# A change to a kernel

A Trainium2 kernel in raw Bass. Each change is traced through the code before it is run; then its result is given, and at the end why.

## The kernel

This version passes the check below. Parts that the changes do not touch are left out, as marked.

~~~python
from contextlib import ExitStack
import concourse.bass as bass
from concourse import mybir
ALU = mybir.AluOpType
ACT = mybir.ActivationFunctionType
AX = mybir.AxisListType
F32 = mybir.dt.float32
F32R = mybir.dt.float32r
F16 = mybir.dt.float16
BF16 = mybir.dt.bfloat16
P = 128
EPS = 1e-5
HEADS = 16
MAX_AHEAD = 4
LAG = 3
DMA = 16
def at_least(eng, sem, value):
    if isinstance(value, int) and value <= 0:
        return
    eng.wait_ge(sem, value)
def xattn_ffn(nc, x, ctx, norm_g, norm_b, tnorm_g, tnorm_b, Wq, bq, Wk, bk, Wv, bv,
              U1, V1, b1, U2, V2, b2, out):
    B, T, D = x.shape
    N, L = ctx.shape[1], ctx.shape[2]
    HD = D // HEADS
    RANK, F = V1.shape
    assert D == 512 and RANK == P and HD == 32
    DC, LC, FC = D // P, L // P, F // P
    TB = 512
    TT = TB // P
    BLOCKS = B * T // TB
    PER_B = T // TB
    G = HEADS // 4
    J = 4
    KS = 3 * HD + 2
    VW = HD + 1
    HALF = HEADS // 2
    SCALE = float(HD) ** -0.5
    xf = x.rearrange("b t d -> (b t) d")
    of = out.rearrange("b t d -> (b t) d")
    with ExitStack() as stack:
# ... lines 42 to 45 left out
        def sem(name):
            return stack.enter_context(nc.semaphore(name))
        wq = sb("wq", [P, 2, DC, D], F32R)
        u1 = sb("u1", [P, 2, DC, RANK], F32R)
        v1 = sb("v1", [P, 2, F], F32R)
        u2 = sb("u2", [P, 2, FC, RANK], F32R)
        v2 = sb("v2", [P, 2, D], F32R)
        bqs = sb("bqs", [P, DC])
        b1s = sb("b1s", [P, FC])
        q_bias = sb("q_bias", [P, DC])
        b2_all = sb("b2_all", [P, D])
# ... lines 57 to 60 left out
        xn = sb("xn", [P, TT, D])
        ytmp = sb("ytmp", [P, 2, D])
        y_half = [ytmp[:, tt // 2, D // 2 * (tt % 2):D // 2 * (tt % 2 + 1)] for tt in range(TT)]
        xt = sb("xt", [P, 2, DC, TB], F32R)
# ... lines 65 to 67 left out
        qs = sb("qs", [P, J, G, TB], F32R)
# ... lines 69 to 71 left out
        ks = sb("ks", [KS, J, G, N], F32R)
        kbd = sb("kbd", [P, G, J * N], F32R)
        vs = sb("vs", [N, HEADS, 3, VW], BF16)
        mv1 = sb("mv1", [P, TT, 2])
        ln1 = sb("ln1", [P, 6, TT])
        st2 = sb("st2", [P, TT, 2, 6])
        st1 = st2[:, :, 1, :]
# ... lines 79 to 84 left out
        pair = [psum(f"pair{i}") for i in range(2)]
        sc = [psum(f"sc{i}") for i in range(2)]
        dv = [psum(f"dv{i}") for i in range(4)]
        score_banks = [sc[0], pair[0], sc[1]]
        q_banks = [pair[1], pair[0], pair[1], dv[3]]
        hidden_banks = [sc[0], sc[1], pair[0]]
        t2_banks = [sc[0], sc[1], dv[0], dv[1]]
        t1_banks = [pair[0], sc[0], sc[1], pair[1]]
        k_dram = nc.dram_tensor("k_dram", (2, P, G, B, N), F32, kind="Internal").ap()
        v_dram = nc.dram_tensor("v_dram", (B, N, HEADS * 3 * VW), BF16, kind="Internal").ap()
        raw = pw[:, :, :].rearrange("p a f -> p (a f)").bitcast(F32)
        offset = [0]
        def stage(rows, cols, parts):
            a = raw[:, offset[0]:offset[0] + rows * cols].rearrange("p (c n) -> p c n", c=rows)
            offset[0] += rows * cols
            return a
        wq_raw = stage(DC, D, P)
        wk_raw = stage(LC, D, P)
        wv_raw = stage(LC, D, P)
        v2_raw = stage(1, D, P)
        u1_raw = stage(DC, RANK, P)
        u2_raw = stage(FC, RANK, P)
        v1_raw = x1[:, :, :].rearrange("p t d -> p (t d)")
        qflat = ql[:, :, :].rearrange("p g t -> p (g t)")
# ... lines 109 to 129 stand in the diff
        ph_done = sem("ph_done")
        pl_even = sem("pl_even"); pl_odd = sem("pl_odd")
        st1_part = sem("st1_part"); st1_done = sem("st1_done"); ln1_step = sem("ln1_step")
        norm1 = sem("norm1")
        rinv_done = sem("rinv_done"); x1_half = sem("x1_half"); x1_sum = sem("x1_sum"); tables_in = sem("tables_in")
        st2_part = sem("st2_part"); st2_done = sem("st2_done"); ln2_step = sem("ln2_step")
        norm2_act = sem("norm2_act"); norm2_dve = sem("norm2_dve"); x1_b2 = sem("x1_b2")
        h_hi = sem("h_hi"); h_even = sem("h_even"); h_odd = sem("h_odd")
        u2_done = sem("u2_done")
        m_red = sem("m_red"); m_hi = sem("m_hi"); m_lo = sem("m_lo")
        dve_waited = sem("dve_waited"); pool_waited = sem("pool_waited")
        LN1_STEPS, LN2_STEPS = 9, 6
# ... lines 142 to 147 stand in the diff
                if has_next:
                    p0 = PROLOGUE_PAIR + 14 * k
                    self.q = [p0, p0 + 1, p0 + 2, p0 + 7]
                    self.t2, self.pu1 = p0 + 3, p0 + 8
                    self.pu2 = p0 + 10 if has_x else p0 + 9
                    self.t1 = [p0 + 9, p0 + 11, p0 + 12, p0 + 13]
                    self.x_use = p0 - DC
# ... lines 155 to 159 left out
                self.v2 = d0 + 28 if has_next else d0 + 8
                self.sb, self.v1 = 32 * k, 32 * k + 16
# ... lines 162 to 171 left out
        T1_FIRST, Q_FIRST, T1_SECOND = 0, 4, 8
        block = stack.enter_context(nc.Block())
        @block.sync
        def _(sp):
            def tokens(ap, j):
                return ap[bass.ds(j * TB, TB), :].rearrange("(t p) d -> p t d", p=P)
            def load_keys(batch):
                for row, part in ((0, 0), (HD, 0), (2 * HD, 1)):
                    for j in range(J):
                        sp.dma_start(ks[row:row + HD, j].bitcast(F32),
                                     k_dram[part, HD * j:HD * (j + 1), :, bass.ds(batch, 1), :]
                                     .rearrange("d g b n -> d g (b n)")).then_inc(ks_in, DMA)
            def load_diagonal(batch):
                for j in range(J):
                    sp.dma_start(kbd[HD * j:HD * (j + 1), :, N * j:N * (j + 1)].bitcast(F32),
                                 k_dram[0, HD * j:HD * (j + 1), :, bass.ds(batch, 1), :]
                                 .rearrange("d g b n -> d g (b n)")).then_inc(kbd_in, DMA)
            def stack_q(a, b, low_in):
                for row, part, done in ((HD, ql, low_in), (0, qh, q_in), (2 * HD, qh, q_in)):
                    for j in range(J):
                        sp.dma_start(qs[row:row + HD, j, a:b].bitcast(F32),
                                     part[HD * j:HD * (j + 1), a:b].bitcast(F32)).then_inc(done, DMA)
            def stack_max():
                for part in range(2):
# ... lines 196 to 241 stand in the diff
                    load_diagonal((k + 1) // PER_B)
                    sp.wait_ge(sc_full, t.sb + HEADS)
                    load_keys((k + 1) // PER_B)
                    sp.wait_ge(dv_full, t.pv + 2 * TT)
                    sp.dma_start(vs[:].rearrange("n h i w -> n (h i w)"),
                                 v_dram[bass.ds((k + 1) // PER_B, 1)].rearrange("b n f -> (b n) f")
                                 ).then_inc(vs_in, DMA)
                    sp.wait_ge(pair_lo, t.q[1] + 1)
                    stack_q(0, G // 2, ql_in)
                if t.has_x:
                    sp.wait_ge(pair_full, t.t2 + DC)
                    sp.dma_start(xn[:], tokens(xf, k + 2)).then_inc(x_in, DMA)
                if t.has_next:
                    sp.wait_ge(pair_lo, t.q[G - 1] + 1)
                    stack_q(G // 2, G, ql_last_in)
                    sp.wait_ge(dv_free, t.mt + TT)
                    stack_max()
                sp.wait_ge(dv_free, t.v2 + TT)
# ... lines 260 to 263 left out
        def _(pe):
# ... lines 265 to 274 left out
            def turn_x(bank, c, tiles=range(TT)):
                for tt in tiles:
                    mm = pe.transpose(bank[:, P * tt:P * (tt + 1)], xn[:, tt, P * c:P * (c + 1)], ident[:])
                return mm
            def project_q(use, g, c, bank, x_use):
                if g == 0:
                    pe.wait_ge(pair_lo, x_use + c + 1)
                mm = three(bank[:], lambda i: wq[:, i, c, P * g:P * (g + 1)],
                           lambda i: xt[:, i, c, :], c == 0, c == DC - 1)
                if c == DC - 1:
                    mm.then_inc(pair_full, 1)
            def max_pass(use, s):
                g, tt = divmod(s, TT)
                bank = dv_bank(use + s, s)
                pe.matmul(bank[:, 0:J * N], qh[:, g, P * tt:P * (tt + 1)], kbd[:, g, :],
                          start=True, stop=True).then_inc(dv_full, 1)
            def turn_max(use, blk):
                pe.wait_ge(m_lo, blk + 1)
                at_least(pe, dv_free, use - 3)
                for tt in range(TT):
                    mm = pe.transpose(dv[0][0:2 * HEADS, P * tt:P * (tt + 1)], msp[:, tt, :], ident[:])
                mm.then_inc(dv_full, TT)
            def scores(t, h):
                g, j = divmod(h, J)
                if t.has_next and h < 3:
                    chunk = (None, 2, None)[h] if t is first else (1, 0, 2)[h]
                    if chunk is not None:
                        pe.wait_ge(pair_lo, t.x_use + chunk + 1)
# ... lines 303 to 311 stand in the diff
                          start=True, stop=True).then_inc(sc_full, 1)
            def weights_values(t, half, tt, h):
                o = dv[tt][:, VW * (h - HALF * half):VW * (h - HALF * half + 1)]
                w = [pw[0:N, i, TB * h + P * tt:TB * h + P * (tt + 1)] for i in range(2)]
                terms = [(0, 0), (0, 1), (0, 2), (1, 0), (1, 1)]
                for n, (i, v) in enumerate(terms):
                    mm = pe.matmul(o, w[i], vs[:, h, v, :], start=(n == 0), stop=(n == len(terms) - 1))
                return mm
            def weights_ready(t, h):
                pe.wait_ge(pl_odd if h % 2 else pl_even, HALF * t.k + h // 2 + 1)
            def output_rows(t, tt):
                if t.has_next and tt == TT - 1:
                    pe.wait_ge(dv_free, t.mt + TT)
                three(dv[(tt + 1) % TT][:], lambda i: mid[:, i, P * tt:P * (tt + 1)], lambda i: v2[:, i, :],
                      True, True).then_inc(dv_full, 1)
            pe.wait_ge(consts, 1)
            pe.wait_ge(setup_step, 1)
            for c in range(LC):
# ... lines 330 to 373 stand in the diff
                    scores(t, h)
                    if h < HALF:
                        if t.has_next and h % 2:
                            if h == 1:
                                pe.wait_ge(pair_lo, t.x_use + DC)
                            project_q(t.q[0], 0, h // 2, q_banks[0], t.x_use)
                    else:
# ... lines 381 to 385 left out
                        for tt in range(TT):
                            mm = weights_values(t, 0, tt, h - HALF)
                            if h == HEADS - 1:
                                mm.then_inc(dv_full, 1)
                if t.has_next:
                    pe.wait_ge(sc_done, t.sb + HEADS - 2)
                    for c in range(DC):
                        project_q(t.q[1], 1, c, q_banks[1], t.x_use)
                for tt in range(TT):
                    for h in range(HALF, HEADS):
# ... lines 396 to 399 left out
                        mm = weights_values(t, 1, tt, h)
                    mm.then_inc(dv_full, 1)
                if t.has_next:
                    pe.wait_ge(pair_lo, t.q[0] + 1)
                    for c in range(DC):
# ... lines 405 to 408 left out
                pe.wait_ge(sc_done, t.sb + HEADS)
                pe.wait_ge(dv_free, t.pv + TT + 2)
                pe.wait_ge(norm2_act, t.norm2)
                for c in range(DC):
                    turn_x(t2_banks[c], c, range(0, TT // 2))
                if t.has_next:
                    project_q(t.q[3], 3, 2, q_banks[3], t.x_use)
                pe.wait_ge(norm2_dve, t.norm2)
                for c in range(DC):
                    turn_x(t2_banks[c], c, range(TT // 2, TT)).then_inc(pair_full, 1)
# ... lines 419 to 425 stand in the diff
                mm.then_inc(pair_full, 1)
                if t.has_next:
                    pe.wait_ge(kbd_in, DMA * KBD_DMAS * (k + 2))
                    for s in range(MAX_AHEAD):
                        if s == 2:
                            pe.wait_ge(pair_lo, t.q[G - 1] + 1)
                        max_pass(t.sa, s)
                pe.wait_ge(pair_lo, t.pu1 + 1)
                for s in range(FC + LAG):
                    if s < FC:
                        if s >= 3:
                            pe.wait_ge(sc_done, t.v1 + s - 2)
                        three(hidden_banks[s % 3][:], lambda i: v1[:, i, P * s:P * (s + 1)], lambda i: mid[:, i, :],
                              True, True).then_inc(sc_full, 1)
                        if t.has_next and s + MAX_AHEAD < TT * G:
                            if s + MAX_AHEAD == (G - 1) * TT:
                                pe.wait_ge(pair_hi, t.q[G - 1] + 1)
                            max_pass(t.sa, s + MAX_AHEAD)
                    if s >= LAG:
# ... lines 445 to 448 left out
                        mm = three(acc[:], lambda i: u2[:, i, f, :], lambda i: x1t[:, i, f % 4, :],
                                   f == 0, f == FC - 1)
                        mm.then_inc(u2_done if f < FC - 1 else pair_full, 1)
                    if t.has_x and s == FC + LAG - 2:
                        pe.wait_ge(norm1, TT * (k + 3))
                        pe.wait_ge(sc_done, t.v1 + FC - 1)
                        turn_x(t1_banks[0], 0).then_inc(pair_full, 1)
                if t.has_next:
                    turn_max(t.mt, k + 1)
                if t.has_x:
                    for c in range(1, 3):
                        pe.wait_ge(sc_done, t.v1 + FC)
                        turn_x(t1_banks[c], c).then_inc(pair_full, 1)
                pe.wait_ge(pair_lo, t.pu2 + 1)
                for tt in range(TT):
                    output_rows(t, tt)
                    if t.has_x and tt == 0:
                        turn_x(t1_banks[DC - 1], DC - 1).then_inc(pair_full, 1)
            run(pe, body)
        @block.scalar
        def _(act):
            def high(use, bank, o, bias=None):
                act.wait_ge(pair_full, use + 1)
                if bias is None:
                    act.activation(o, bank[:], ACT.Copy).then_inc(pair_hi, 1)
                else:
                    act.activation(o, bank[:], ACT.Identity, bias=bias).then_inc(pair_hi, 1)
# ... lines 476 to 492 stand in the diff
            def body(t):
                k = t.k
                for h in range(HEADS):
                    act.wait_ge(sc_full, t.sb + h + 1)
                    at_least(act, pl_odd if h % 2 else pl_even, HALF * k + (h - 4) // 2 + 1)
                    ins = act.activation(pt[:, h % 4, :], score_banks[h % 3][0:N, :], ACT.Exp)
                    if h % 4 == 0:
# ... lines 500 to 506 stand in the diff
                    high(t.q[1], q_banks[1], qh[:, 1, :], q_bias[:, 1:2])
                act.wait_ge(ln2_step, LN2_STEPS * k + 4)
                for tt in range(2):
                    act.activation(xn[:, tt, :], x1[:, tt, :], ACT.Identity, bias=ln2[:, 3, tt:tt + 1],
                                   scale=ln2[:, 1, tt:tt + 1]).then_inc(norm2_act, 1)
                if t.has_next:
                    high(t.q[2], q_banks[2], qh[:, 2, :], q_bias[:, 2:3])
                for c in range(DC):
                    high(t.t2 + c, t2_banks[c], x1t[:, 0, c, :])
                if t.has_next:
                    high(t.q[3], q_banks[3], qh[:, 3, :], q_bias[:, 3:4])
                high(t.pu1, pair[0], mid[:, 0, :])
                if t.has_next:
                    act.wait_ge(ql_in, DMA * QL_DMAS * (k + 2))
# ... lines 521 to 527 stand in the diff
                                         bias=b1s[:, f:f + 1])
                    if f % 2 == 0:
                        ins = act.activation(x1t[:, 0, f % 4, :], hidden_banks[f % 3][:], ACT.Gelu_apprx_tanh,
                                             bias=b1s[:, f:f + 1])
                    ins.then_inc(sc_done, 1)
                    if t.has_x and f >= FC - TT:
# ... lines 534 to 541 stand in the diff
                if t.has_next:
                    load_table(ACT.Exp, 2 * k + 2)
                if t.has_x:
                    for c in range(1, DC):
                        high(t.t1[c], t1_banks[c], xt[:, 0, c, :])
            run(act, body)
        @block.vector
        def _(dve):
            def low(use, bank, o, hi, bias=None):
                dve.wait_ge(pair_hi, use + 1)
                if bias is None:
                    dve.tensor_tensor(o, bank[:], hi.bitcast(F32), ALU.subtract).then_inc(pair_lo, 1)
                else:
                    dve.scalar_tensor_tensor(out=o, in0=bank[:], scalar=bias, in1=hi.bitcast(F32),
                                             op0=ALU.add, op1=ALU.subtract).then_inc(pair_lo, 1)
            def stats(src, st, mv, part, done, n):
                for tt in range(TT):
                    ins = dve.bn_stats(st[:, tt, :], src[:, tt, :])
                ins.then_inc(part, 1)
                dve.wait_ge(part, n + 1)
                dve.nop().then_inc(dve_waited, 1)
                for tt in range(TT):
                    ins = dve.bn_aggr(mv[:, tt, :], st[:, tt, :])
                ins.then_inc(done, 1)
            def reduce_max(use, s):
                g, tt = divmod(s, TT)
                dve.wait_ge(dv_full, use + s + 1)
                o = mneg[:, tt, :].rearrange("p (j g) -> p j g", j=J)[:, :, g]
                dve.tensor_reduce(o, dv[s % 4][:, 0:J * N].rearrange("p (j n) -> p j n", j=J), AX.X, ALU.max,
                                  negate=True).then_inc(dv_free, 1)
            def split_max(blk, use):
                dve.wait_ge(dv_free, use)
                hi, lo = msp[:, :, 0:HEADS], msp[:, :, HEADS:2 * HEADS]
                dve.tensor_copy(hi.bitcast(F32R), mneg).then_inc(m_hi, 1)
                dve.wait_ge(m_hi, blk + 1)
                dve.tensor_tensor(lo.bitcast(F32R), mneg, hi, ALU.subtract).then_inc(m_lo, 1)
            def save_max(blk, use):
# ... lines 579 to 586 stand in the diff
            ins.then_inc(ctx_stats, 1)
            dve.wait_ge(ctx_stats, 1)
            for b in range(B):
                ins = dve.bn_aggr(mv2[0:N, b, :], st2[0:N, b, 0, :])
            ins.then_inc(ctx_stats, 1)
            dve.wait_ge(ctx_coef, 2)
            for b in range(B):
# ... lines 594 to 659 stand in the diff
                dve.wait_ge(dv_full, use + tt + 1)
                dve.tensor_tensor(x1[:, tt, :], dv[(tt + 1) % TT][:], x1[:, tt, :], ALU.add).then_inc(dv_free, 1)
            def divide(t, half, tt):
                bank = dv[tt][:, 0:HALF * VW].rearrange("p (h w) -> p h w", w=VW)
                u = TT * half + tt
                dve.wait_ge(dv_full, t.pv + u + 1)
                dve.reciprocal(rinv[:, tt % 2, :], bank[:, :, HD]).then_inc(rinv_done, 1)
                dve.wait_ge(rinv_done, 2 * TT * t.k + u + 1)
                dve.tensor_tensor(y_half[tt].rearrange("p (h d) -> p h d", d=HD), bank[:, :, 0:HD],
                                  rinv[:, tt % 2, :].unsqueeze(2).to_broadcast([P, HALF, HD]),
                                  ALU.mult).then_inc(dv_free, 1)
            def body(t):
                k = t.k
                for h in range(HEADS):
                    if h % 4:
                        dve.wait_ge(sc_done, t.sb + h + 1)
                        hi, lo = (pw[0:N, i, TB * h:TB * (h + 1)] for i in range(2))
                        dve.tensor_copy(hi, pt[:, h % 4, :]).then_inc(ph_done, 1)
                        if h % 2:
                            dve.wait_ge(ph_done, PH * k + 3 * (h // 4) + h % 4)
                            dve.tensor_tensor(lo, pt[:, h % 4, :], hi, ALU.subtract).then_inc(pl_odd, 1)
# ... lines 681 to 684 left out
                for tt in range(TT + 1):
# ... lines 686 to 691 left out
                    if tt:
                        done = tt - 1
                        dve.wait_ge(x1_sum, TT * k + done + 1)
                        ins = dve.bn_stats(st2[:, done, 1, :], x1[:, done, D // 2:D])
                        if done % 2:
# ... lines 697 to 699 left out
                            for i in (done - 1, done):
                                ins = dve.bn_aggr(mv2[:, i, :], st2[:, i, :, :])
# ... lines 702 to 716 left out
                for f in range(FC):
# ... lines 718 to 728 left out
                    if t.has_x:
                        if f == 1:
                            dve.wait_ge(x_in, DMA * (k + 3))
                        if 1 <= f < 1 + TT:
                            ins = dve.bn_stats(st1[:, f - 1, :], xn[:, f - 1, :])
                        if f == TT:
                            ins.then_inc(st1_part, 1)
                        if f == 1 + TT:
                            dve.wait_ge(st1_part, k + 3)
                            dve.nop().then_inc(dve_waited, 1)
                            for tt in range(TT):
                                ins = dve.bn_aggr(mv1[:, tt, :], st1[:, tt, :])
# ... lines 741 to 756 left out
        def _(pool):
            def coefficients1(n, part=None):
                mean, var = mv1[:, :, 0], mv1[:, :, 1]
                s = LN1_STEPS * n
                if part in (None, 0):
                    coefficients1_first(var, s)
                if part in (None, 1):
                    coefficients1_second(var, s)
                if part in (None, 2):
                    coefficients1_third(mean, s)
# ... lines 767 to 781 left out
            def coefficients1_third(mean, s):
# ... lines 783 to 789 left out
                pool.wait_ge(ln1_step, s + 9)
            def normalise(tt):
                pool.nop().then_inc(pool_waited, 1)
                pool.tensor_scalar(xn[:, tt, :], xn[:, tt, :], ln1[:, 4, tt:tt + 1], ln1[:, 5, tt:tt + 1],
                                   ALU.mult, ALU.add).then_inc(norm1, 1)
            def residual(t, half, tt):
                pool.wait_ge(dv_free, t.pv + TT * half + tt + 1)
                part = x1[:, tt, D // 2 * half:D // 2 * (half + 1)]
                pool.tensor_tensor(part, part, y_half[tt], ALU.add).then_inc(x1_sum if half else x1_half, 1)
            def coefficients2(t, half):
# ... lines 800 to 802 left out
                pool.nop().then_inc(pool_waited, 1)
                pool.tensor_scalar(ln2[:, 0, a:b], mv2[:, a:b, 1], EPS, 1.0, ALU.add, ALU.mult).then_inc(ln2_step, 1)
                pool.wait_ge(ln2_step, s + 1)
                pool.tensor_tensor(ln2[:, 1, a:b], ln2[:, 0, a:b], mhalf[:, a:b], ALU.pow).then_inc(ln2_step, 1)
                if half == 0:
                    pool.wait_ge(ln2_step, s + 2)
                    pool.tensor_tensor(ln2[:, 2, a:b], mv2[:, a:b, 0], ln2[:, 1, a:b], ALU.mult).then_inc(ln2_step, 1)
                    pool.wait_ge(ln2_step, s + 3)
                    pool.nop().then_inc(pool_waited, 1)
                    pool.tensor_scalar(ln2[:, 3, a:b], ln2[:, 2, a:b], -1.0, 0.0, ALU.mult,
                                       ALU.add).then_inc(ln2_step, 1)
            pool.memset(mhalf[:], -0.5)
            pool.memset(ident[:], 0.0).then_inc(const_step, 1)
# ... lines 816 to 844 stand in the diff
                    if h % 4:
                        pool.wait_ge(ph_done, PH * k + 3 * (h // 4) + h % 4)
                    else:
                        pool.wait_ge(sc_done, t.sb + h + 1)
                    hi, lo = (pw[0:N, i, TB * h:TB * (h + 1)] for i in range(2))
                    pool.tensor_tensor(lo, pt[:, h % 4, :], hi, ALU.subtract).then_inc(pl_even, 1)
# ... lines 851 to 858 left out
                for n in range(FC // 2):
                    f = 2 * n
                    pool.wait_ge(sc_done, t.v1 + f + 1)
                    pool.tensor_tensor(x1t[:, 1, f % 4, :], ql[:, f % 4, :], x1t[:, 0, f % 4, :].bitcast(F32),
                                       ALU.subtract).then_inc(h_even, 1)
                    if n in (0, 1, 2, 5):
                        tt = min(n, TT - 1)
                        if n == 0:
                            pool.wait_ge(norm2_act, t.norm2)
                            pool.wait_ge(norm2_dve, t.norm2)
                            if t is first:
                                pool.wait_ge(row_in, DMA * 2)
# ... lines 871 to 900 left out
~~~

## The check

Each version is built for the chip and then run in the instruction-level simulator with its race detector on. The run must end, and the outputs must be finite and agree with the reference within bounds. A version can fail by a data race, a semaphore race, a deadlock, NaN or inf, wrong values, a read of memory that it has not written, or a refusal by the build. The simulator fills memory that was never written with NaN and refuses most reads of bytes that still belong to an earlier tile.

## Change 1, to the kernel above

~~~diff
--- before.py
+++ after.py
@@ -109,21 +109,24 @@
         c_raw = qflat[0:N, 0:B * L].rearrange("p (b l) -> p b l", b=B)
         c_nrm = qflat[0:N, B * L:2 * B * L].rearrange("p (b l) -> p b l", b=B)
         c_t = ytmp[:, 1, 0:LC * B * N].rearrange("p (c n) -> p c n", c=LC)
+        other = raw[0:N, DC * D:DC * D + HEADS * 3 * VW // 2]
+        v_other = other.bitcast(BF16).rearrange("n (h i w) -> n h i w", h=HEADS, i=3)
+        vf = raw[0:N, DC * D + HEADS * 3 * VW // 2:DC * D + HEADS * 3 * VW // 2 + D]
         vecs = 2 * B * L
         ng, nb, tg, tb, bks = (qflat[:, vecs + 4 * i:vecs + 4 * i + n] for i, n in enumerate((DC, DC, LC, LC, DC)))
         kf = ytmp[:, 0, 0:B * N]
-        k_hl = [qs[:, g, 0:2, 0:B * N] for g in range(G)]
+        k_hl = qs[:, 0:G, 0:2, 0:B * N]
         bv_all = b2_all[0:N, :]
         x_in = sem("x_in"); x1_in = sem("x1_in"); out_done = sem("out_done")
-        ctx_in = sem("ctx_in"); vec_in = sem("vec_in"); row_in = sem("row_in")
-        wq_in = sem("wq_in"); wkv_in = sem("wkv_in"); v1_in = sem("v1_in"); ffn_in = sem("ffn_in")
-        k_saved = sem("k_saved"); v_saved = sem("v_saved")
+        ctx_in = sem("ctx_in"); kv_vec_in = sem("kv_vec_in"); vec_in = sem("vec_in"); row_in = sem("row_in")
+        wq_in = sem("wq_in"); wk_in = sem("wk_in"); wv_in = sem("wv_in"); v1_in = sem("v1_in"); ffn_in = sem("ffn_in")
+        k_saved = sem("k_saved"); v_saved = sem("v_saved"); v_other_saved = sem("v_other_saved")
         ks_in = sem("ks_in"); kbd_in = sem("kbd_in"); vs_in = sem("vs_in")
         q_in = sem("q_in"); ql_in = sem("ql_in"); ql_last_in = sem("ql_last_in"); m_in = sem("m_in")
         consts = sem("consts"); cleared = sem("cleared"); const_step = sem("const_step")
         setup_pe = sem("setup_pe"); setup_dve = sem("setup_dve"); setup_step = sem("setup_step")
         ctx_stats = sem("ctx_stats"); ctx_coef = sem("ctx_coef")
-        w_hi = sem("w_hi"); w_lo = sem("w_lo"); wq_hi = sem("wq_hi"); wq_lo = sem("wq_lo")
+        w_hi = sem("w_hi"); w_lo = sem("w_lo"); u2_lo = sem("u2_lo"); wq_hi = sem("wq_hi"); wq_lo = sem("wq_lo")
         pair_full = sem("pair_full"); pair_hi = sem("pair_hi"); pair_lo = sem("pair_lo")
         sc_full = sem("sc_full"); sc_done = sem("sc_done")
         dv_full = sem("dv_full"); dv_free = sem("dv_free")
@@ -142,6 +145,7 @@
         PH = HEADS - HEADS // 4
         PROLOGUE_PAIR, PROLOGUE_DV = 3 * 4, TT * G + TT
         Q_DMAS, QL_DMAS, K_DMAS, KBD_DMAS = 4 * J, J, 3 * J, J
+        Q_FIRST_DMAS = 2 * J
         class Turn:
             def __init__(self, k, has_next=True, has_x=True):
                 self.k, self.has_next, self.has_x = k, has_next, has_x
@@ -196,46 +200,54 @@
                     sp.dma_start(qs[3 * HD + part:3 * HD + part + 1].bitcast(F32)
                                  .rearrange("p j g t -> p (j g) t"),
                                  mrow[HEADS * part:HEADS * (part + 1), :]).then_inc(m_in, DMA)
+            sp.dma_start(c_raw, ctx.rearrange("b n l -> n b l")).then_inc(ctx_in, DMA)
+            for dst, src in ((tg, tnorm_g), (tb, tnorm_b), (bks, bk)):
+                sp.dma_start(dst, src).then_inc(kv_vec_in, DMA)
+            sp.dma_start(wk_raw, Wk.rearrange("(c p) n -> p c n", p=P)).then_inc(wk_in, DMA)
             sp.dma_start(xn[:], tokens(xf, 0)).then_inc(x_in, DMA)
-            sp.dma_start(c_raw, ctx.rearrange("b n l -> n b l")).then_inc(ctx_in, DMA)
-            for dst, src in ((ng, norm_g), (nb, norm_b), (tg, tnorm_g), (tb, tnorm_b), (bqs[:], bq),
-                             (bks, bk), (b1s[:], b1)):
+            for dst, src in ((ng, norm_g), (nb, norm_b), (bqs[:], bq), (b1s[:], b1)):
                 sp.dma_start(dst, src).then_inc(vec_in, DMA)
             sp.dma_start(wq_raw, Wq.rearrange("(c p) n -> p c n", p=P)).then_inc(wq_in, DMA)
-            sp.dma_start(wk_raw, Wk.rearrange("(c p) n -> p c n", p=P)).then_inc(wkv_in, DMA)
-            sp.dma_start(wv_raw, Wv.rearrange("(c p) n -> p c n", p=P)).then_inc(wkv_in, DMA)
+            sp.dma_start(wv_raw, Wv.rearrange("(c p) n -> p c n", p=P)).then_inc(wv_in, DMA)
             sp.dma_start(bv_all, bv.rearrange("(a d) -> a d", a=1).to_broadcast([N, D])).then_inc(row_in, DMA)
             sp.dma_start(u1_raw, U1.rearrange("(c p) n -> p c n", p=P)).then_inc(ffn_in, DMA)
             sp.dma_start(v2_raw[:, 0, :], V2).then_inc(ffn_in, DMA)
             sp.dma_start(u2_raw, U2.rearrange("(c p) n -> p c n", p=P)).then_inc(ffn_in, DMA)
             sp.dma_start(v1_raw, V1).then_inc(v1_in, DMA)
-            for g in range(G):
-                sp.wait_ge(setup_dve, LC + 1 + g + 1)
-                for part in range(2):
-                    sp.dma_start(k_dram[part, :, g].rearrange("p b n -> p (b n)"),
-                                 k_hl[g][:, part, :].bitcast(F32)).then_inc(k_saved, DMA)
+            sp.wait_ge(setup_dve, LC + G)
+            sp.wait_ge(cleared, 2)
+            for j in range(J):
+                sp.dma_start(kbd[HD * j:HD * (j + 1), :, N * j:N * (j + 1)].bitcast(F32),
+                             k_hl[HD * j:HD * (j + 1), :, 0, 0:N].bitcast(F32)).then_inc(kbd_in, DMA)
             sp.wait_ge(pair_full, T1_FIRST + DC)
             sp.dma_start(xn[:], tokens(xf, 1)).then_inc(x_in, DMA)
-            sp.wait_ge(k_saved, DMA * 2 * G)
-            sp.wait_ge(cleared, 2)
-            load_diagonal(0)
-            load_keys(0)
+            for row, part in ((0, 0), (HD, 0), (2 * HD, 1)):
+                for j in range(J):
+                    sp.dma_start(ks[row:row + HD, j].bitcast(F32),
+                                 k_hl[HD * j:HD * (j + 1), :, part, 0:N].bitcast(F32)).then_inc(ks_in, DMA)
+            for part in range(2):
+                sp.dma_start(k_dram[part].rearrange("p g b n -> p g (b n)"),
+                             k_hl[:, :, part, :].bitcast(F32)).then_inc(k_saved, DMA)
             sp.wait_ge(pair_lo, Q_FIRST + G)
-            stack_q(0, G // 2, ql_in)
-            stack_q(G // 2, G, ql_last_in)
-            for n, b in enumerate(reversed(range(B))):
-                sp.wait_ge(setup_dve, LC + 1 + G + n + 1)
-                sp.dma_start(v_dram[b], vs[:].rearrange("n h i w -> n (h i w)")).then_inc(v_saved, DMA)
-            sp.dma_start(b2_all[:], b2.rearrange("(a d) -> a d", a=1).to_broadcast([P, D])).then_inc(row_in, DMA)
+            sp.wait_ge(kbd_in, DMA * KBD_DMAS)
+            sp.wait_ge(ks_in, DMA * K_DMAS)
+            sp.wait_ge(k_saved, DMA * 2)
+            stack_q(0, G, ql_in)
+            sp.wait_ge(setup_dve, LC + G + 1 + 1)
+            sp.dma_start(v_dram[1], v_other.rearrange("n h i w -> n (h i w)")).then_inc(v_other_saved, DMA)
             sp.wait_ge(dv_free, PROLOGUE_DV)
             stack_max()
+            sp.wait_ge(setup_dve, LC + G + 1 + B)
+            sp.dma_start(v_dram[0], vs[:].rearrange("n h i w -> n (h i w)")).then_inc(v_saved, DMA)
+            sp.dma_start(b2_all[:], b2.rearrange("(a d) -> a d", a=1).to_broadcast([P, D])).then_inc(row_in, DMA)
             def body(t):
                 k = t.k
                 if t is not first:
                     sp.wait_ge(out_done, DMA * k)
                 else:
-                    sp.wait_ge(v_saved, DMA * B)
-                    sp.wait_ge(w_lo, 4)
+                    sp.wait_ge(v_saved, DMA)
+                    sp.wait_ge(v_other_saved, DMA)
+                    sp.wait_ge(w_lo, 3)
                 sp.dma_start(x1[:], tokens(xf, k)).then_inc(x1_in, DMA)
                 if t.has_next:
                     sp.wait_ge(dv_full, t.pv)
@@ -303,9 +315,9 @@
                 at_least(pe, sc_done, t.sb + h - 2)
                 bank = score_banks[h % 3]
                 if h == 0:
-                    pe.wait_ge(q_in, DMA * Q_DMAS * (t.k + 1))
+                    pe.wait_ge(q_in, DMA * (Q_DMAS * t.k + Q_FIRST_DMAS))
                     pe.wait_ge(ql_in, DMA * QL_DMAS * (t.k + 1))
-                    pe.wait_ge(ql_last_in, DMA * QL_DMAS * (t.k + 1))
+                    at_least(pe, ql_last_in, DMA * QL_DMAS * t.k)
                     pe.wait_ge(m_in, DMA * 2 * (t.k + 1))
                     pe.wait_ge(ks_in, DMA * K_DMAS * (t.k + 1))
                 pe.matmul(bank[0:N, :], ks[:, j, g, :], qs[0:KS, j, g, :],
@@ -330,44 +342,49 @@
                 for b in range(B):
                     mm = pe.transpose(dv[c][:, N * b:N * (b + 1)], c_nrm[:, b, P * c:P * (c + 1)], ident[0:N, 0:N])
                 mm.then_inc(setup_pe, 1)
-            pe.wait_ge(wq_in, DMA)
-            pe.wait_ge(vec_in, DMA * 7)
-            for g in range(G):
-                for c in range(DC):
-                    mm = pe.matmul(dv[3][:, g:g + 1], wq_raw[:, c, P * g:P * (g + 1)], nb[:, c:c + 1],
-                                   start=(c == 0), stop=(c == DC - 1))
-            mm.then_inc(setup_pe, 1)
-            pe.wait_ge(wkv_in, DMA * 2)
+            pe.wait_ge(wk_in, DMA)
             pe.wait_ge(setup_dve, LC)
             for g in range(G):
                 for c in range(LC):
                     mm = pe.matmul((pair + sc)[g][:, 0:B * N], wk_raw[:, c, P * g:P * (g + 1)], c_t[:, c, :],
                                    start=(c == 0), stop=(c == LC - 1))
                 mm.then_inc(setup_pe, 1)
+            pe.wait_ge(wq_in, DMA)
+            pe.wait_ge(vec_in, DMA * 4)
+            for g in range(G):
+                for c in range(DC):
+                    mm = pe.matmul(dv[3][:, g:g + 1], wq_raw[:, c, P * g:P * (g + 1)], nb[:, c:c + 1],
+                                   start=(c == 0), stop=(c == DC - 1))
+            mm.then_inc(setup_pe, 1)
             pe.wait_ge(norm1, TT)
-            pe.wait_ge(setup_dve, LC + 1 + 2)
+            pe.wait_ge(setup_dve, LC + 2)
             for c in range(DC):
                 turn_x(pair_bank(T1_FIRST + c, c), c).then_inc(pair_full, 1)
+            pe.wait_ge(wv_in, DMA)
+            pe.wait_ge(setup_dve, LC + G)
+            for b in reversed(range(B)):
+                for c in range(LC):
+                    mm = pe.matmul(sc[b][0:N, :], c_t[:, c, N * b:N * (b + 1)], wv_raw[:, c, :],
+                                   start=(c == 0), stop=(c == LC - 1))
+                mm.then_inc(setup_pe, 1)
             pe.wait_ge(wq_lo, 1)
             for g in range(G):
                 for c in range(DC):
                     if c == 0:
                         pair_bank(Q_FIRST + g, g)
                     project_q(Q_FIRST + g, g, c, pair[g % 2], T1_FIRST)
-            for n, b in enumerate(reversed(range(B))):
-                for c in range(LC):
-                    mm = pe.matmul(dv[n][0:N, :], c_t[:, c, N * b:N * (b + 1)], wv_raw[:, c, :],
-                                   start=(c == 0), stop=(c == LC - 1))
-                mm.then_inc(setup_pe, 1)
             pe.wait_ge(pair_hi, Q_FIRST + G)
             pe.wait_ge(kbd_in, DMA * KBD_DMAS)
-            pe.wait_ge(setup_dve, LC + 1 + G + B)
             for s in range(TT * G):
                 max_pass(0, s)
+            turn_max(TT * G, 0)
             pe.wait_ge(norm1, TT * 2)
             for c in range(DC):
                 turn_x(pair_bank(T1_SECOND + c, c), c).then_inc(pair_full, 1)
-            turn_max(TT * G, 0)
+            pe.wait_ge(w_lo, 2)
+            pe.wait_ge(u2_lo, 1)
+            pe.wait_ge(v_other_saved, DMA)
+            pe.wait_ge(setup_dve, LC + G + 1 + B)
             def body(t):
                 k = t.k
                 for h in range(HEADS):
@@ -419,7 +436,7 @@
                 if t.has_next:
                     project_q(t.q[3], 3, 3, q_banks[3], t.x_use)
                 if t is first:
-                    pe.wait_ge(w_lo, 4)
+                    pe.wait_ge(w_lo, 3)
                 for c in range(DC):
                     pe.wait_ge(pair_lo, t.t2 + c + 1)
                     mm = three(pair[0][:], lambda i: u1[:, i, c, :], lambda i: x1t[:, i, c, :], c == 0, c == DC - 1)
@@ -476,17 +493,32 @@
             def load_table(func, n):
                 at_least(act, tables_in, n)
                 act.activation(tables[:], mhalf[:, 0:1], func).then_inc(tables_in, 1)
+            def normalise(tt):
+                act.activation(xn[:, tt, :], xn[:, tt, :], ACT.Identity, bias=ln1[:, 5, tt:tt + 1],
+                               scale=ln1[:, 4, tt:tt + 1]).then_inc(norm1, 1)
+            act.wait_ge(wq_in, DMA)
+            act.wait_ge(vec_in, DMA * 4)
+            for c in range(DC):
+                act.activation(wq[:, 0, c, :], wq_raw[:, c, :], ACT.Identity, scale=ng[:, c:c + 1]).then_inc(wq_hi, 1)
+            act.wait_ge(ln1_step, LN1_STEPS)
+            for tt in range(TT // 2, TT):
+                normalise(tt)
+            for c in range(DC):
+                high(T1_FIRST + c, pair[c % 2], xt[:, 0, c, :])
             act.wait_ge(ffn_in, DMA * 3)
             act.copy(u1[:, 0], u1_raw).then_inc(w_hi, 1)
             act.copy(v2[:, 0], v2_raw[:, 0, :]).then_inc(w_hi, 1)
-            act.copy(u2[:, 0], u2_raw).then_inc(w_hi, 1)
-            act.wait_ge(v1_in, DMA)
-            act.copy(v1[:, 0], v1_raw).then_inc(w_hi, 1)
-            for c in range(DC):
-                high(T1_FIRST + c, pair[c % 2], xt[:, 0, c, :])
-            act.wait_ge(setup_dve, LC + 1)
+            act.wait_ge(setup_dve, LC + G + 1)
             for g in range(G):
                 high(Q_FIRST + g, pair[g % 2], qh[:, g, :], q_bias[:, g:g + 1])
+                if g == 0:
+                    act.copy(u2[:, 0], u2_raw).then_inc(w_hi, 1)
+                if g == 1:
+                    act.wait_ge(v1_in, DMA)
+                    act.copy(v1[:, 0], v1_raw).then_inc(w_hi, 1)
+            act.wait_ge(ln1_step, LN1_STEPS * 2)
+            for tt in range(TT // 2, TT):
+                normalise(tt)
             for c in range(DC):
                 high(T1_SECOND + c, pair[c % 2], xt[:, 0, c, :])
             load_table(ACT.Exp, 0)
@@ -500,7 +532,7 @@
                         ins = act.activation(pw[0:N, 0, TB * h:TB * (h + 1)], score_banks[h % 3][0:N, :], ACT.Exp)
                     ins.then_inc(sc_done, 1)
                     if t.has_next and h == 7:
-                        act.wait_ge(q_in, DMA * Q_DMAS * (k + 1))
+                        act.wait_ge(q_in, DMA * (Q_DMAS * k + Q_FIRST_DMAS))
                         high(t.q[0], q_banks[0], qh[:, 0, :], q_bias[:, 0:1])
                 load_table(ACT.Gelu_apprx_tanh, 2 * k + 1)
                 if t.has_next:
@@ -521,7 +553,7 @@
                 for f in range(FC):
                     act.wait_ge(sc_full, t.v1 + f + 1)
                     if t.has_next and f == G // 2:
-                        act.wait_ge(ql_last_in, DMA * QL_DMAS * (k + 2))
+                        act.wait_ge(ql_last_in, DMA * QL_DMAS * (k + 1))
                     if f >= 4:
                         act.wait_ge(u2_done, (FC - 1) * k + f - 3)
                     ins = act.activation(ql[:, f % 4, :], hidden_banks[f % 3][:], ACT.Gelu_apprx_tanh,
@@ -534,8 +566,7 @@
                         if f == FC - TT:
                             act.wait_ge(ln1_step, LN1_STEPS * (k + 3))
                         tt = f - (FC - TT)
-                        act.activation(xn[:, tt, :], xn[:, tt, :], ACT.Identity, bias=ln1[:, 5, tt:tt + 1],
-                                       scale=ln1[:, 4, tt:tt + 1]).then_inc(norm1, 1)
+                        normalise(tt)
                 if t.has_x:
                     high(t.t1[0], t1_banks[0], xt[:, 0, 0, :])
                 high(t.pu2, pair[1], mid[:, 0, :])
@@ -579,8 +610,6 @@
                 at_least(dve, m_in, DMA * 2 * blk)
                 dve.wait_ge(dv_full, use + TT)
                 dve.tensor_copy(mrow, dv[0][0:2 * HEADS, :]).then_inc(dv_free, TT)
-            dve.wait_ge(x_in, DMA)
-            stats(xn, st1, mv1, st1_part, st1_done, 0)
             dve.wait_ge(ctx_in, DMA)
             for b in range(B):
                 ins = dve.bn_stats(st2[0:N, b, 0, :], c_raw[:, b, :])
@@ -594,66 +623,64 @@
                 ins = dve.tensor_scalar(c_nrm[:, b, :], c_raw[:, b, :], mv2[0:N, b, 0:1], ln2[0:N, 1, b:b + 1],
                                         ALU.subtract, ALU.mult)
             ins.then_inc(setup_step, 1)
-            dve.wait_ge(vec_in, DMA * 7)
+            dve.wait_ge(kv_vec_in, DMA * 3)
             for c in range(LC):
                 dve.wait_ge(setup_pe, c + 1)
                 dve.tensor_scalar(c_t[:, c, :], dv[c][:, 0:B * N], tg[:, c:c + 1], tb[:, c:c + 1],
                                   ALU.mult, ALU.add).then_inc(setup_dve, 1)
-            dve.wait_ge(setup_pe, LC + 1)
-            dve.tensor_tensor(q_bias[:], dv[3][:, 0:DC], bqs[:], ALU.add).then_inc(setup_dve, 1)
-            dve.wait_ge(wq_in, DMA)
+            dve.wait_ge(x_in, DMA)
+            stats(xn, st1, mv1, st1_part, st1_done, 0)
+            for g in range(G):
+                dve.wait_ge(setup_pe, LC + g + 1)
+                dve.wait_ge(setup_dve, LC + g)
+                dve.tensor_scalar(kf, (pair + sc)[g][:, 0:B * N], bks[:, g:g + 1], SCALE,
+                                  ALU.add, ALU.mult).then_inc(m_red, 1)
+                dve.wait_ge(m_red, 2 * g + 1)
+                dve.tensor_copy(k_hl[:, g, 0, :], kf).then_inc(m_red, 1)
+                dve.wait_ge(m_red, 2 * g + 2)
+                dve.tensor_tensor(k_hl[:, g, 1, :], kf, k_hl[:, g, 0, :].bitcast(F32), ALU.subtract).then_inc(setup_dve, 1)
             for c in range(DC):
-                ins = dve.tensor_scalar(wq[:, 0, c, :], wq_raw[:, c, :], ng[:, c:c + 1], None, ALU.mult)
-            ins.then_inc(wq_hi, 1)
-            dve.wait_ge(wq_hi, 1)
-            for c in range(DC):
+                dve.wait_ge(wq_hi, c + 1)
                 ins = dve.scalar_tensor_tensor(out=wq[:, 1, c, :], in0=wq_raw[:, c, :], scalar=ng[:, c:c + 1],
                                                in1=wq[:, 0, c, :].bitcast(F32), op0=ALU.mult, op1=ALU.subtract)
             ins.then_inc(wq_lo, 1)
-            for g in range(G):
-                dve.wait_ge(setup_pe, LC + 1 + g + 1)
-                dve.wait_ge(setup_dve, LC + 1 + g)
-                dve.tensor_scalar(kf, (pair + sc)[g][:, 0:B * N], bks[:, g:g + 1], SCALE,
-                                  ALU.add, ALU.mult).then_inc(m_red, 1)
-                dve.wait_ge(m_red, 2 * g + 1)
-                dve.tensor_copy(k_hl[g][:, 0, :], kf).then_inc(m_red, 1)
-                dve.wait_ge(m_red, 2 * g + 2)
-                dve.tensor_tensor(k_hl[g][:, 1, :], kf, k_hl[g][:, 0, :].bitcast(F32), ALU.subtract).then_inc(setup_dve, 1)
+            dve.wait_ge(setup_pe, LC + G + 1)
+            dve.tensor_tensor(q_bias[:], dv[3][:, 0:DC], bqs[:], ALU.add).then_inc(setup_dve, 1)
+            def values(b):
+                n = B - 1 - b
+                step = 2 * G + 6 * n
+                if n == 0:
+                    dve.wait_ge(row_in, DMA)
+                    dve.wait_ge(cleared, 3)
+                dve.wait_ge(setup_pe, LC + G + 1 + n + 1)
+                dve.tensor_tensor(vf, sc[b][0:N, :], bv_all, ALU.add).then_inc(m_red, 1)
+                rest = vf.rearrange("n (h d) -> n h d", h=HEADS)
+                for i in range(3):
+                    part = (vs if b == 0 else v_other)[:, :, i, 0:HD]
+                    dve.wait_ge(m_red, step + 2 * i + 1)
+                    dve.tensor_copy(part, rest).then_inc(m_red, 1)
+                    dve.wait_ge(m_red, step + 2 * i + 2)
+                    if i < 2:
+                        dve.tensor_tensor(rest, rest, part, ALU.subtract).then_inc(m_red, 1)
+                dve.nop().then_inc(setup_dve, 1)
             for c in range(DC):
                 low(T1_FIRST + c, pair[c % 2], xt[:, 1, c, :], xt[:, 0, c, :])
             for g in range(G):
                 low(Q_FIRST + g, pair[g % 2], ql[:, g, :].bitcast(F32R), qh[:, g, :], q_bias[:, g:g + 1])
-            dve.wait_ge(row_in, DMA)
-            dve.wait_ge(cleared, 3)
-            step = 2 * G
-            for n, b in enumerate(reversed(range(B))):
-                vf = ytmp[0:N, 0, :].rearrange("n (h d) -> n h d", h=HEADS)
-                if n:
-                    dve.wait_ge(v_saved, DMA * n)
-                dve.wait_ge(setup_pe, LC + 1 + G + n + 1)
-                dve.tensor_tensor(ytmp[0:N, 0, :], dv[n][0:N, :], bv_all, ALU.add).then_inc(m_red, 1)
-                step += 1
-                dve.wait_ge(m_red, step)
-                for i in range(3):
-                    part = vs[:, :, i, 0:HD]
-                    dve.tensor_copy(part, vf).then_inc(m_red, 1)
-                    step += 1
-                    dve.wait_ge(m_red, step)
-                    if i < 2:
-                        dve.tensor_tensor(vf, vf, part, ALU.subtract).then_inc(m_red, 1)
-                        step += 1
-                        dve.wait_ge(m_red, step)
-                dve.nop().then_inc(setup_dve, 1)
-            dve.wait_ge(x_in, DMA * 2)
-            dve.wait_ge(norm1, TT)
-            stats(xn, st1, mv1, st1_part, st1_done, 1)
+                if g == 0:
+                    values(1)
+                if g == 2:
+                    dve.wait_ge(w_hi, 3)
+                    dve.tensor_tensor(u2[:, 1], u2_raw, u2[:, 0].bitcast(F32), ALU.subtract).then_inc(u2_lo, 1)
             for s in range(TT * G):
                 reduce_max(0, s)
             split_max(0, TT * G)
+            dve.wait_ge(x_in, DMA * 2)
+            stats(xn, st1, mv1, st1_part, st1_done, 1)
+            save_max(0, TT * G)
+            values(0)
             for c in range(DC):
                 low(T1_SECOND + c, pair[c % 2], xt[:, 1, c, :], xt[:, 0, c, :])
-            save_max(0, TT * G)
-            dve.wait_ge(w_lo, 4)
             def output_rows(blk, use, tt):
                 if tt == 0:
                     dve.wait_ge(x1_b2, TT * (blk + 1))
@@ -816,29 +843,32 @@
             pool.wait_ge(const_step, 1)
             pool.affine_select(out=ident[:], in_=ident[:], compare_op=ALU.not_equal, fill=1.0, base=0,
                                pattern=[[-1, P]], channel_multiplier=1).then_inc(consts, 1)
+            pool.memset(kbd[:].bitcast(F32), 0.0).then_inc(cleared, 1)
+            pool.wait_ge(cleared, 1)
+            pool.memset(ks[3 * HD:KS].bitcast(F32), 1.0).then_inc(cleared, 1)
             pool.wait_ge(ctx_stats, 2)
             pool.tensor_scalar(ln2[0:N, 0, 0:B], mv2[0:N, 0:B, 1], EPS, 1.0, ALU.add, ALU.mult).then_inc(ctx_coef, 1)
             pool.wait_ge(ctx_coef, 1)
             pool.tensor_tensor(ln2[0:N, 1, 0:B], ln2[0:N, 0, 0:B], mhalf[0:N, 0:B], ALU.pow).then_inc(ctx_coef, 1)
             pool.wait_ge(st1_done, 1)
             coefficients1(0)
-            for tt in range(TT):
+            for tt in range(TT // 2):
                 normalise(tt)
-            pool.memset(kbd[:].bitcast(F32), 0.0).then_inc(cleared, 1)
-            pool.wait_ge(cleared, 1)
-            pool.memset(ks[3 * HD:KS].bitcast(F32), 1.0).then_inc(cleared, 1)
             pool.wait_ge(cleared, 2)
             pool.memset(vs[:, :, 0, HD:VW], 1.0)
+            pool.wait_ge(setup_pe, LC + G)
+            pool.memset(v_other[:, :, 0, HD:VW], 1.0)
+            pool.memset(v_other[:, :, 1:3, HD:VW], 0.0)
             pool.memset(vs[:, :, 1:3, HD:VW], 0.0).then_inc(cleared, 1)
-            for n, (w, w_raw) in enumerate(((u1, u1_raw), (v2, v2_raw[:, 0, :]), (u2, u2_raw), (v1, v1_raw))):
+            for n, (w, w_raw) in enumerate(((u1, u1_raw), (v2, v2_raw[:, 0, :]))):
                 pool.wait_ge(w_hi, n + 1)
                 pool.tensor_tensor(w[:, 1], w_raw, w[:, 0].bitcast(F32), ALU.subtract).then_inc(w_lo, 1)
-                if n == 1:
-                    pool.wait_ge(st1_done, 2)
-                    coefficients1(1)
-                    pool.wait_ge(pair_full, T1_FIRST + DC)
-                    for tt in range(TT):
-                        normalise(tt)
+            pool.wait_ge(st1_done, 2)
+            coefficients1(1)
+            for tt in range(TT // 2):
+                normalise(tt)
+            pool.wait_ge(w_hi, 4)
+            pool.tensor_tensor(v1[:, 1], v1_raw, v1[:, 0].bitcast(F32), ALU.subtract).then_inc(w_lo, 1)
             def body(t):
                 k = t.k
                 for h in range(0, HEADS, 2):
~~~

### Trace

1. Hunks in order.
- Names: `v_other` (bf16) and `vf` (fp32) are carved from `raw` (that is, `pw`). `k_hl` becomes one view of `qs`. Semaphores `kv_vec_in`, `wk_in`, `wv_in`, `v_other_saved` and `u2_lo` are added.
- `Q_FIRST_DMAS = 2 * J`.
- SP prologue: loads reordered. `kbd` and `ks` are filled from `qs` directly. One `stack_q(0, G, ql_in)`. V of batch 1 is saved from `v_other`, batch 0 from `vs`.
- `scores`: new counts for `q_in` and `ql_last_in`.
- PE prologue: K before the q bias, V into `sc[b]`, `turn_max` earlier, new waits before the body. `w_lo` 4 becomes 3.
- : writes `wq` high, normalises tiles 2 and 3, places the u2 and v1 copies among the Q highs. Body counts change.
- DVE: stats later, K earlier, `values(1)`, u2 low, `values(0)` late.
- Pool: clears first, normalises tiles 0 and 1, memsets `v_other`, makes the lows of u1, v2 and v1.

2. Space inside `raw`. `wq_raw` is columns 0..2047 and `wk_raw` starts at 2048. `v_other` takes 16*3*33/2 = 792 columns, 2048..2839. `vf` takes 2840..3351. `wk_raw` is LC*512 columns, and LC is not printed. With LC = 3 it ends at 3583 and `vf` fits. With LC = 2 it ends at 3071, so `vf` enters `wv_raw`. Does a V matmul still read that? `values(1)` waits only for the first V matmul, `setup_pe` LC+G+2. It is issued after `low(Q_FIRST + 0)`, though, which waits `pair_hi` 5, hence `pair_full` 5. That increment comes from `project_q` g=0, issued on PE after both V groups. The Trainium skill's TensorE page says matmuls complete in program order, so `wv_raw` is dead by then. The overlap does no harm for LC = 2 or 3.

3. `v_other` memsets on Pool lie within `wk_raw` and follow `pool.wait_ge(setup_pe, LC + G)`, the end of the K matmuls. DVE writes values after `cleared` 3, which is on the last memset. The last memset covers `vs`, and each Pool core serves its own partitions in order, so the earlier memsets are done. The columns differ as well.

4. `m_red` by hand. K takes 1..8. `values(1)` has step 8: add 9, copy 10, subtract 11, copy 12, subtract 13, copy 14. The loop waits 9, 10, ..., 14, the last before the nop. A nop is not a completion signal, but the wait for 14 precedes it. `values(0)` has step 14 and ends at 20. No other printed line increments `m_red` between them.

5. `setup_dve`: c_t reaches LC, K reaches LC+G, q bias LC+G+1, `values(1)` +2, `values(0)` +3. SP waits LC+G before reading `qs`, LC+G+2 before `v_other` and LC+G+3 before `vs`. `b2` overwrites `bv_all` after LC+G+3, when both adds are done. `setup_pe`: transposes LC, K LC+G, bias LC+G+1, V +2 and +3. These match DVE's waits.

6. PSUM. V goes to `sc[1]`, `sc[0]`, which held K groups 3 and 2; `pe.wait_ge(setup_dve, LC + G)` covers them. First transposes into `pair` wait LC+2. `dv[3]` holds the q bias until DVE reads it. `max_pass` s=3 writes it after `pair_hi` 8, and ACT passed `setup_dve` LC+G+1 before those highs, so it is ordered. `dv[0]` for `turn_max`: `dv_free` 13 is exactly the reduce of s=12. `sc[0]` keeps V until `values(0)`; PE waits LC+G+1+B before scores.

7. `qs` reuse. `stack_q` overwrites K rows after `kbd_in` 4 DMAs, `ks_in` 12 and `k_saved` 2. All match the issued counts. The source `k_hl[32j.., :, part, 0:N]` is [32, G, N], batch 0, the shape of the destination. `cleared` 2 precedes the diagonal DMA. `k_dram` gets [P, G, B*N] per part, so later loads find the same layout.

8. `ql` over the old contents of `qflat`. `ng` is read by ACT; DVE waits `wq_hi` 4 before. `nb` is read by PE; the q bias wait covers it. `bks` and `tg` are read earlier by DVE itself, which waits on `m_red` and `setup_dve` after those reads, and `c_nrm` by the transposes, waited by `setup_pe`. For loads, DVE needs `kv_vec_in` 3 for `tg`, `tb`, `bks`; `bqs` arrives through PE's `vec_in` 4.

9. Two engines increment `norm1`. Can the second block's Pool increments stand in for ACT's first ones? Pool's second pair needs `st1_done` 2, then `x_in` 2, then `pair_full` 4, then PE's `norm1` >= 4. All four first increments come before. That same chain guards `xn`, `mv1` and `ln1`, replacing the removed `norm1` and `pair_full` waits. The second wait, for 8, needs all eight.

10. Body counts. The prologue gives `q_in` 8 DMAs and each turn adds 16. Need at turn k: 16k+8, as written, at both places. `ql_in` gets 4+4k, so (k+1) and (k+2) hold. `ql_last_in` gets 0 in the prologue: turn 0 skips through `at_least`, and ACT waits 4(k+1) after the turn's own second stack. Turn 1: `q_in` 24, `ql_last_in` 4, both consistent. Left-out lines might name these counts; nothing is concluded from them.

11. Weights. `w_hi`: u1 1, v2 2, u2 3, v1 4. DVE waits 3 for u2, Pool 4 for v1. Before the body PE waits `w_lo` 2, `u2_lo` 1, `v_other_saved` and LC+G+1+B, so every raw region of `pw` is dead before ACT's first Exp into it. `x1` is loaded after `w_lo` 3, so `v1_raw` has been read. The u1 matmul waits `w_lo` 3.

12. Deadlock? SP issues all weight loads before its first wait. It then needs LC+G (K), then `pair_full` 4, then `pair_lo` 8. That last one needs `values(1)` (V, `row_in`, `cleared` 3) and `w_hi` 3, which ACT gives after Q high 0, before DVE's low 2 can block. Pool reaches `cleared` 3 after K only. DVE then reduces all 16, splits, does stats with `x_in` 2 already issued, and saves. PE gives `turn_max` before waiting `norm1` 8, so `save_max` is fed. ACT's tiles 2 and 3 wait `ln1_step` 18, which Pool gives after `st1_done` 2 and u1, v2. `values(0)` waits nothing later. No cycle.

13. Legality. `wq` high on ACT uses a per-partition scale, an SBUF operand of 128 partitions. Pool touches no PSUM. DVE operands of `values` start at partition 0 with one PSUM input. 792 fp32 columns bitcast to 1584 bf16, at a 4-byte start. DMAs touch SBUF and DRAM only.

14. Weighing: nothing found fails. The riskiest new access is `vf` next to or over `wv_raw`, closed by `low(Q_FIRST + g, ...)` ahead of `values(1)`. Remaining risk lies in unprinted aliases such as `mrow` and in hidden counts. The expected result is a pass.

Verdict before the run: it passes the check (chance of passing: 83 in 100).

### Result

The version passed the check.

## Why change 1 passed

A near version failed with a semaphore race:

~~~text
SemaphoreRace: PE (I-556) waits for semaphore $113 v_saved >= 16, which can be met by SP (I-108) (incremented it to 16) and also by SP (I-113) (incremented it to 32): on hardware the wait may pass after either.
~~~

From that version to this one (the hunks that bear on the fault; one other is left out):

~~~diff
--- before.py
+++ after.py
@@ -121,5 +121,5 @@
         ctx_in = sem("ctx_in"); kv_vec_in = sem("kv_vec_in"); vec_in = sem("vec_in"); row_in = sem("row_in")
         wq_in = sem("wq_in"); wk_in = sem("wk_in"); wv_in = sem("wv_in"); v1_in = sem("v1_in"); ffn_in = sem("ffn_in")
-        k_saved = sem("k_saved"); v_saved = sem("v_saved")
+        k_saved = sem("k_saved"); v_saved = sem("v_saved"); v_other_saved = sem("v_other_saved")
         ks_in = sem("ks_in"); kbd_in = sem("kbd_in"); vs_in = sem("vs_in")
         q_in = sem("q_in"); ql_in = sem("ql_in"); ql_last_in = sem("ql_last_in"); m_in = sem("m_in")
@@ -235,5 +235,5 @@
             stack_q(0, G, ql_in)
             sp.wait_ge(setup_dve, LC + G + 1 + 1)
-            sp.dma_start(v_dram[1], v_other.rearrange("n h i w -> n (h i w)")).then_inc(v_saved, DMA)
+            sp.dma_start(v_dram[1], v_other.rearrange("n h i w -> n (h i w)")).then_inc(v_other_saved, DMA)
             sp.wait_ge(dv_free, PROLOGUE_DV)
             stack_max()
@@ -246,5 +246,6 @@
                     sp.wait_ge(out_done, DMA * k)
                 else:
-                    sp.wait_ge(v_saved, DMA * B)
+                    sp.wait_ge(v_saved, DMA)
+                    sp.wait_ge(v_other_saved, DMA)
                     sp.wait_ge(w_lo, 3)
                 sp.dma_start(x1[:], tokens(xf, k)).then_inc(x1_in, DMA)
@@ -383,5 +384,5 @@
             pe.wait_ge(w_lo, 2)
             pe.wait_ge(u2_lo, 1)
-            pe.wait_ge(v_saved, DMA)
+            pe.wait_ge(v_other_saved, DMA)
             pe.wait_ge(setup_dve, LC + G + 1 + B)
             def body(t):
~~~

The weakest point is the release of `pw`. `v_other` is a bf16 view of `raw`, so the save to `v_dram[1]` must finish reading before the first turn's Exp writes `pw`. The gate is `pe.wait_ge(v_other_saved, DMA)` before the body. ACT's score Exps follow PE's scores through `sc_full`.

In the near version both V saves incremented `v_saved`, and PE waited for 16. SP issued the `v_dram[0]` save after `setup_dve` and `dv_free` waits, with no wait for the first save. The message names the pair: I-108, which brings the count to 16, and I-113, which brings it to 32. Either could satisfy PE's wait.

The Trainium skill's DMA page explains why this matters: a DMA's 16 increments come from engines that finish independently, and two DMAs in flight on one semaphore can fill each other's count. PE could then pass with the first save still reading `v_other`. Damaged V in DRAM is the likely result on a chip, not run.

Now `v_other_saved` has one incrementing DMA and `v_saved` has one. SP's first turn waits for both, and `load_diagonal`, `load_keys` and the later V load come after that. The deciding rule comes from the message, and the DMA page supports it. The rewritten `m_red` waits keep the same counts.

The trace in hindsight. The forecast was right. Step 11 decided the relevant place: it lists `v_other_saved` among PE's waits before the first Exp into `pw`. It never asked which DMAs increment that semaphore, so the near version's hazard was closed by the name and not by a count. Step 9 asked that question only for `norm1`, and its chain holds.

Step 12 says Pool reaches `cleared` 3 "after K only". Pool also waits `ctx_stats` 2 and `st1_done` 1 before that memset. Those come from earlier DVE work, so there is still no cycle.

These printed counts recount correctly: `m_red` 8, 14, 20; `dv_free` 13; `q_in` 8 and then 24 DMAs; columns 2840 to 3351. Steps 2 and 10 rest partly on the unprinted LC and omitted lines. The pass settles the doubt about `mrow` and hidden counts for the simulator only.

To carry over. When a prologue change lets two DMA saves be in flight together and a consumer waits for only one, check that every increment of that semaphore which the wait does not count is ordered after the wait or after the increments that it counts.
